# A change to a kernel

A Trainium2 kernel in raw Bass. Each change is traced through the code before it is run; then its result is given, and at the end why.

## The inputs

From the reference program:

~~~python
kernel_name = 'mk_vit_tower_d1_tok_img1024_r4_f737c2'
~~~

The reference program's inputs, by name, type and shape:

~~~text
x: float32 [16, 3, 256, 256]
L0_tok_scharr: float32 [2, 1, 3, 3]
L0_attn_w_in: float32 [1336, 256]
L0_attn_w_out: float32 [256, 512]
L0_attn_dt_bias: float32 [8]
L0_attn_D: float32 [8]
L0_ffn_shared_w1: float32 [1024, 256]
L0_ffn_shared_w2: float32 [256, 1024]
L0_ffn_experts_w1: float32 [8, 1024, 256]
L0_ffn_experts_w2: float32 [8, 256, 1024]
L0_ffn_gate_w: float32 [8, 256]
~~~

## The kernel

This version passes the check below. Parts that the changes do not touch are left out, as marked.

~~~python
import concourse.bass as bass
from concourse import mybir
from contextlib import ExitStack
import numpy as np
F32, F16, I32 = mybir.dt.float32, mybir.dt.float16, mybir.dt.int32
ACT = mybir.ActivationFunctionType
ALU = mybir.AluOpType
AX = mybir.AxisListType
P = 128
NIMG, W = 16, 256
NT = NIMG * W // P
NTOK = NIMG * W
NH, HD, R, NS = 8, 64, 32, 128
DI = NH * HD
NE, HID = 8, 1024
UNIT = 2 * HID * W // P
KC, HC = W // P, HID // P
NX = (2 * NTOK + NE * (P - 1)) // P
C_BR, C_CR, C_BN, C_CN = 0, 128, 256, 352
C_X, C_Z, C_M = 448, 960, 1472
NM = 3 * NH + R
WI = C_M + NM
K_ID, K_UP, K_UNI, K_S, K_IO, K_TI, K_PH, K_END = 0, 128, 384, 512, 896, 904, 1032, 1160
GRAY = (0.2989, 0.587, 0.114)
MAGIC = 1.5 * 2.0 ** 23
S_U, S_W = 64.0, 256.0
S_OG = 16.0
S_G, S_T = 256.0, 16.0
S_GATED = S_OG * 0.5 / (S_U * S_W)
S_Q = 256.0
S_FX, S_FW, S_FH = 64.0, 1024.0, 256.0
EPS = 1e-5
# ... lines 33 to 40 stand in the diff
        self.areas = [[a, 0] for a in areas]
    def take(self, n, dt):
        cols = n * (1 if dt == F16 else 2)
        cols += cols % 2
        for a in self.areas:
            if a[1] + cols <= a[0].shape[1]:
                v = a[0][:, a[1]:a[1] + cols]
                a[1] += cols
                return v if dt == F16 else v.bitcast(dt)
        raise MemoryError(f"no room for {cols * 2} bytes: {[x[0].shape[1] - x[1] for x in self.areas]}")
def build(nc, x, consts, taps, edge_taps, w_in, w_out, bias_row, d_row, w_gate, w_ffn, out, stop=None, dump=None):
    root = ExitStack()
    with root:
        ff = [root.enter_context(nc.sbuf_tensor(n, [P, (NE + 1) * UNIT], F16)) for n in ("ffn_hi", "ffn_lo")]
        scratch = root.enter_context(nc.sbuf_tensor("scratch", [P, 32000], F16))
        psum = [root.enter_context(nc.psum_tensor(f"bank{i}", [P, 512], F32)) for i in range(8)]
        h_dram = nc.dram_tensor("h_mid", (NTOK, W), F32).ap()
        xd = nc.dram_tensor("x_rows", (NTOK + -(-NX // NIMG) * NIMG * P, W), F32).ap()
        yd = nc.dram_tensor("y_rows", (NX * P, W), F32).ap()
        keep = Arena([scratch[:, 0:2600]])
        ident = keep.take(P, F32)
        logits = keep.take(NT * NE, F32)
        gate1, gate2 = keep.take(NT, F32), keep.take(NT, F32)
        slots = [keep.take(NT, I32) for _ in range(2)]
        yslots = [keep.take(NT, I32) for _ in range(2)]
        tile_expert = keep.take(NX, I32)
        iota_e = keep.take(NE, F32)
        tri = keep.take(P, F16)
        ones = keep.take(P, F16)
        rest = scratch[:, 2600:32000]
        mix = Arena([rest] + [f[:, NEARLY * UNIT:(NE + 1) * UNIT] for f in ff])
        m = dict(
            h_dram=h_dram, xd=xd, yd=yd, ident=ident, logits=logits, gates=(gate1, gate2), slots=slots,
            yslots=yslots, tile_expert=tile_expert, iota_e=iota_e, tri=tri, ones=ones, ff=ff, psum=psum, rest=rest)
        mixer_memory(mix, m)
        setup_block(nc, m, consts, taps, edge_taps, w_in, w_out, bias_row, d_row, w_gate)
        if stop == "setup":
            return
        mixer_block(nc, m, x, w_ffn)
        if stop == "mixer":
            return
        expert_block(nc, m, consts, w_ffn, out)
# ... lines 83 to 134 left out
def setup_block(nc, m, consts, taps, edge_taps, w_in, w_out, bias_row, d_row, w_gate):
    with ExitStack() as ctx:
        sem = lambda n: ctx.enter_context(nc.semaphore(n))
# ... lines 138 to 178 left out
        def _(dve):
# ... lines 180 to 194 left out
            for ch in range(2):
                for dx in range(3):
                    for dy in range(3):
# ... lines 198 to 201 left out
                        else:
                            dve.wait_ge(s_band, n)
                            nc.vector.scalar_tensor_tensor(bandf[:, ch, dx, :], shift, tap, bandf[:, ch, dx, :],
                                                           ALU.mult, ALU.add).then_inc(s_band, 1)
# ... lines 206 to 235 left out
def mixer_block(nc, m, x, w_ffn):
    with ExitStack() as ctx:
        sem = lambda n: ctx.enter_context(nc.semaphore(n))
# ... lines 239 to 263 left out
        s_cb, s_dec, s_mask, s_sc, s_mt, s_y = (sem(n) for n in (
# ... lines 265 to 275 left out
        def wait(eng, s, v):
            if not isinstance(v, int) or v > 0:
                eng.wait_ge(s, v)
# ... lines 279 to 283 left out
        def program(eng, pieces):
            def step(s, p):
                for name in ORDER:
                    if name not in pieces:
                        continue
                    ahead = {"A": 2, "B": 1, "C": 0, "D": -1}[STAGE.get(name, "B")]
                    if isinstance(s, int) and not 0 <= s + ahead < NIMG:
                        continue
                    pieces[name](s + ahead, (p + ahead) % 2)
            for s in range(-2, 3):
                step(s, s % 2)
            with eng.Fori(1, NIMG // 2 - 2) as j:
                step(2 * j + 1, 1)
                step(2 * j + 2, 0)
            for s in range(NIMG - 3, NIMG + 1):
                step(s, s % 2)
# ... lines 300 to 302 left out
        def _(sp):
            n_fill = -(-NX // NIMG)
            fill = m["xd"][NTOK:NTOK + NIMG * n_fill * P, :].rearrange("(n p) w -> p n w", p=P)
            def image(b):
                sp.dma_start(m["ximg"].rearrange("p c m w -> p (c m) w"),
                             x[bass.ds(b * 768, 768), :].rearrange("(n p) w -> p n w", p=P)).then_inc(s_x, 16)
            def slice_(b):
                sp.dma_start(m["stage"], w_ffn[:, bass.ds(b * n_stage, n_stage)]).then_inc(s_wst, 16)
            def grey(b, p):
# ... lines 312 to 314 left out
                for mt, row in ((0, 0), (1, P - 1)):
                    for q in range(3):
                        src = m["grey"][q % 2][row:row + 1, 1 - mt, 0:W]
                        win = bass.AP(src.tensor, src.offset, [list(src.ap[0]), [1, 3], [1, W]])
                        sp.dma_start(m["halo"][32 * q:32 * q + 3, mt, :], win).then_inc(s_halo, 16)
                if not (isinstance(b, int) and b + 1 >= NIMG):
                    image(b + 1)
            def w(b, p):
                wait(sp, s_w2, b + 1)
                alone(sp)
                if not (isinstance(b, int) and b + 1 >= NIMG):
# ... lines 326 to 332 left out
            def t3(b, p):
                sp.dma_start(fill[:, bass.ds(b * n_fill, n_fill), :],
# ... lines 335 to 337 left out
                row = lambda d: d[bass.ds(b * 2 * P, 2 * P), :].rearrange("(m p) w -> p m w", p=P)
# ... lines 339 to 347 left out
        def _(act):
# ... lines 349 to 370 left out
            def w(b, p):
                act.wait_ge(s_wst, 16 * (b + 1))
                A(m["ff"][0][:, bass.ds(b * n_stage, n_stage)], m["stage"], ACT.Copy, scale=S_FW).then_inc(s_w1, 1)
# ... lines 374 to 439 left out
        def _(pool):
            g = nc.gpsimd
            def rstd(mv, rs, s_in, s_mid, s_out, b):
                pool.wait_ge(s_in, b + 1)
                alone(pool)
                g.tensor_scalar(rs, mv[:, :, 1:2], EPS, None, ALU.add).then_inc(s_mid, 1)
                pool.wait_ge(s_mid, b + 1)
                g.tensor_tensor(rs, rs, m["halfs"].rearrange("p (m o) -> p m o", m=2), ALU.pow).then_inc(s_out, 1)
# ... lines 448 to 451 left out
            def xg(b, p):
                pool.wait_ge(s_gam, b + 1)
                wait(pool, s_y, NH * (b - 1))
# ... lines 455 to 475 left out
            def pair(j):
                def k(b, p):
                    for i in range(2):
# ... lines 479 to 482 left out
                        g.affine_select(out=v, in_=v, compare_op=ALU.is_ge, fill=0.0, base=0,
# ... lines 484 to 489 left out
        def _(dve):
            v = nc.vector
            STT, TS, TT = v.scalar_tensor_tensor, v.tensor_scalar, v.tensor_tensor
# ... lines 493 to 502 left out
            def normed(src, dst, mv, rs, s_r, s_out, b):
                dve.wait_ge(s_r, b + 1)
                for mt in range(2):
                    TS(dst[:, mt, :], src[:, mt, :], mv[:, mt, 0:1], rs[:, mt, :], ALU.subtract,
                       ALU.mult).then_inc(s_out, 1)
            nw = lambda s, b: dve.wait_ge(s, b + 1)
            inv = 1.0 / (S_U * S_W)
            def grey(b, p):
                nw(s_g0, b)
                STT(m["greyf"], m["ximg"][:, 1], GRAY[1], m["greyf"], ALU.mult, ALU.add).then_inc(s_g1, 1)
                nw(s_g1, b)
                STT(m["greyf"], m["ximg"][:, 2], GRAY[2], m["greyf"], ALU.mult, ALU.add).then_inc(s_grey, 1)
                nw(s_yh, b)
                STT(m["grey"][1][:, :, 1:W + 1], m["greyf"], S_G, m["grey"][0][:, :, 1:W + 1], ALU.mult,
                    ALU.subtract).then_inc(s_yl, 1)
            def ln1(b, p):
                for mt in range(2):
                    dve.wait_ge(s_abs, 2 * b + mt + 1)
                    TT(m["absb"][:, mt, 0], m["absb"][:, mt, 0], m["absb"][:, mt, 1], ALU.add).then_inc(s_edge, 1)
# ... lines 522 to 526 left out
            def uT(b, p):
                nw(s_uh, b)
                STT(m["uT"][1], R2[:, :].rearrange("p (k t) -> p k t", k=KC), S_U, m["uT"][0], ALU.mult,
                    ALU.subtract).then_inc(s_ul, 1)
            def w(b, p):
                nw(s_w1, b)
                at = bass.ds(b * n_stage, n_stage)
                STT(m["ff"][1][:, at], m["stage"], S_FW, m["ff"][0][:, at], ALU.mult, ALU.subtract).then_inc(s_w2, 1)
            def pa(b, p):
# ... lines 536 to 538 left out
                STT(m["mi"], R3[:, 384:384 + 2 * NM].rearrange("p (m n) -> p m n", m=2), inv,
                    m["bias_row"].rearrange("p (o n) -> p o n", o=1).to_broadcast([P, 2, NM]),
                    ALU.mult, ALU.add).then_inc(s_mi, 1)
                nw(s_mi, b)
                nw(s_ln, b)
                STT(m["sp"], m["mi"][:, :, 0:2 * NH], 0.0, m["ln"], ALU.max, ALU.add).then_inc(s_sp, 1)
                nw(s_sp, b)
                dt = m["sp"][:, :, 0:NH]
                STT(m["pd"], m["sp"][:, :, NH:2 * NH], 1e-4, dt, ALU.max, ALU.mult).then_inc(s_pd, 1)
            def pb(b, p):
# ... lines 549 to 560 left out
                STT(m["pc"][p][1], m["pd"], S_Q, m["pc"][p][0], ALU.mult, ALU.subtract).then_inc(s_pl, 1)
                nw(s_tt, b)
                TS(m["tr"], m["ttr"], 0.5, 0.5, ALU.mult, ALU.add).then_inc(s_tr, 1)
# ... lines 564 to 572 left out
            def pc(b, p):
                nw(s_qh, b)
                STT(m["qs"][1], m["qf"], S_Q / 2, m["qs"][0], ALU.mult, ALU.subtract).then_inc(s_ql, 1)
# ... lines 576 to 581 left out
            def z(mt):
                def piece(b, p):
                    dve.wait_ge(s_tz, 2 * b + mt + 1)
                    wait(dve, s_og, 2 * (b - 1))
                    STT(m["sz"][p][:, mt], m["tz"], 1.0, R2[:, :], ALU.add, ALU.mult).then_inc(s_sz, 1)
                return piece
            def cg(b, p):
# ... lines 589 to 592 left out
                STT(m["g0"][p][1], R3[:, 0:384], 1.0, m["g0"][p][0], ALU.mult, ALU.subtract).then_inc(s_gl, 1)
            def th(b, p):
# ... lines 595 to 598 left out
                for i, bk in ((0, R0), (1, R1)):
                    TS(t3[:, i], bk[:, :], MAGIC * S_Q, -MAGIC * S_Q, ALU.add, ALU.add).then_inc(s_rnd, 1)
# ... lines 601 to 609 left out
            def xi(b, p):
                dve.wait_ge(s_xb, 2 * b + 2)
                dve.wait_ge(s_xg, 2 * b + 2)
                TT(m["xin"][p], m["xin"][p], m["xprev"], ALU.add).then_inc(s_xin, 1)
            def pair(j):
                def k(b, p):
                    for i in range(2):
# ... lines 617 to 619 left out
                        wait(dve, s_y, n - 1)
                        TT(m["mt"][i], G[i][:, 0:384], m["dec"][i], ALU.mult).then_inc(s_mt, 1)
                return k
            def half(b, p, hh):
                cols = slice(hh * W, (hh + 1) * W)
                dve.wait_ge(s_y, NH * b + 4 * hh + 4)
# ... lines 626 to 629 left out
                TT(m["og"][:, :, cols], y, m["xs"][p][:, :, cols], ALU.add).then_inc(s_yd, 1)
                dve.wait_ge(s_yd, 2 * b + hh + 1)
                TT(m["og"][:, :, cols], m["og"][:, :, cols], m["sz"][p][:, :, cols], ALU.mult).then_inc(s_og, 1)
            def t1(b, p):
                for mt in range(2):
                    dve.wait_ge(s_oh, 2 * b + mt + 1)
                    STT(m["ogT"][1][:, mt], (YB, CB)[mt][:, :].rearrange("p (c t) -> p c t", c=4), S_GATED,
                        m["ogT"][0][:, mt], ALU.mult, ALU.subtract).then_inc(s_ol, 1)
            def t2(b, p):
# ... lines 639 to 641 left out
                STT(m["hout"], R3[:, :].rearrange("p (m w) -> p m w", m=2), 1.0 / (S_OG * S_W), m["h0"][p],
                    ALU.mult, ALU.add).then_inc(s_h, 1)
# ... lines 644 to 649 left out
            def lg(b, p):
                dve.wait_ge(s_lg, b + 1)
                v.tensor_copy(m["logits"][:, bass.ds(b * 2 * NE, 2 * NE)], R1[:, 0:2 * NE]).then_inc(s_lgc, 1)
# ... lines 653 to 656 left out
        def _(pe):
            mm = nc.tensor.matmul
            wi, wo, uT = m["wi"], m["wo"], m["uT"]
            def conv(b, p):
# ... lines 661 to 663 left out
                if isinstance(b, int) and b == 1:
# ... lines 665 to 745 left out
            def score_y(b, p, hd):
# ... lines 747 to 753 left out
                mm(o1, mt_[:, W:384], xin[:, 1, :], start=False, stop=True, skip_group_check=True).then_inc(s_y, 1)
            def pair(j):
                def k(b, p):
                    pc, cum = m["pc"][p], m["cum_t"]
                    if j == 0:
# ... lines 759 to 763 left out
                        pe.wait_ge(s_abs, min(2 * b + 4, 2 * NIMG) if isinstance(b, int) else 2 * b + 4)
# ... lines 765 to 805 left out
            def t2(b, p):
                ahead = min(b + 2, NIMG) if isinstance(b, int) else b + 2
# ... lines 808 to 815 left out
            def t3(b, p):
                pe.wait_ge(s_xn, 2 * b + 2)
                pe.wait_ge(s_bncn, min(b + 3, NIMG) if isinstance(b, int) else b + 3)
                if isinstance(b, int) and b + 3 > NIMG:
# ... lines 820 to 835 left out
def route_memory(a, m):
    e3 = lambda ap: ap.rearrange("p (t e) -> p t e", e=NE)
    rt = {n: e3(a.take(NT * NE, F32)) for n in ("eq", "cand", "l2", "hot1", "hot2", "tot", "incl", "pos")}
    rt["L"] = e3(m["logits"])
    rt["chosen"] = a.take(NT * NE, F16)
    rt.update({n: a.take(NT, F32) for n in ("m1", "m2", "i1", "i2", "gap", "egap", "den", "slot1", "slot2", "ones32")})
    rt.update({n: a.take(NE, F32) for n in ("n_tiles", "ends", "off")})
    rt["tile_no"], rt["n_past"] = a.take(NX, F32), a.take(NX, F32)
    rt["past"] = a.take(NX * NE, F32).rearrange("p (t e) -> p t e", e=NE)
    rt["count"] = 0
    return rt
def _col(ap):
    return ap.rearrange("p (t o) -> p t o", o=1).to_broadcast([P, NT, NE])
# ... lines 849 to 854 left out
def argmax(nc, dve, rt, m, s_step, src, best, where, hot):
# ... lines 856 to 858 left out
    chain(dve, rt, s_step, v.scalar_tensor_tensor(rt["cand"], rt["eq"], -float(NE), _row(m["iota_e"]).to_broadcast([P, NT, NE]),
                                                  ALU.mult, ALU.add))
    chain(dve, rt, s_step, v.tensor_reduce(where, rt["cand"], AX.X, ALU.min))
    chain(dve, rt, s_step, v.tensor_tensor(hot, rt["cand"], _col(where), ALU.is_equal))
def route_first(nc, dve, rt, m, s_step):
    argmax(nc, dve, rt, m, s_step, rt["L"], rt["m1"], rt["i1"], rt["hot1"])
    chain(dve, rt, s_step, nc.vector.scalar_tensor_tensor(rt["l2"], rt["hot1"], -1e30, rt["L"], ALU.mult, ALU.add))
def route_second(nc, dve, rt, m, s_step, s_diff, s_chosen):
    v = nc.vector
    argmax(nc, dve, rt, m, s_step, rt["l2"], rt["m2"], rt["i2"], rt["hot2"])
    v.tensor_tensor(rt["gap"], rt["m2"], rt["m1"], ALU.subtract).then_inc(s_diff, 1)
    v.tensor_tensor(rt["chosen"].rearrange("p (t e) -> p t e", e=NE), rt["hot1"], rt["hot2"], ALU.add).then_inc(s_chosen, 1)
    chain(dve, rt, s_step, v.memset(rt["ones32"], 1.0))
def route_gates(nc, dve, rt, m, s_step, s_exp):
    v = nc.vector
    g1, g2 = m["gates"]
    dve.wait_ge(s_exp, 1)
    chain(dve, rt, s_step, v.tensor_scalar(rt["den"], rt["egap"], 1.0, None, ALU.add))
    chain(dve, rt, s_step, v.reciprocal(g1, rt["den"]))
    chain(dve, rt, s_step, v.tensor_tensor(g2, rt["egap"], g1, ALU.mult))
def route_ranks(nc, dve, rt, m, s_step, s_sums, PRE, TOT):
    v = nc.vector
    psum3 = lambda bank: bank[:, 0:NT * NE].rearrange("p (t e) -> p t e", e=NE)
    dve.wait_ge(s_sums, 1)
    chain(dve, rt, s_step, v.tensor_copy(rt["tot"], psum3(TOT)))
    for e in range(NE):
        last = v.tensor_tensor_scan(rt["incl"][:, :, e], rt["ones32"], rt["tot"][:, :, e], 0.0, ALU.mult, ALU.add)
    chain(dve, rt, s_step, last)
    chain(dve, rt, s_step, v.tensor_tensor(rt["pos"], rt["incl"], rt["tot"], ALU.subtract))
    chain(dve, rt, s_step, v.tensor_tensor(rt["pos"], psum3(PRE), rt["pos"], ALU.add))
def route_offsets(nc, dve, rt, m, s_step):
    v = nc.vector
    chain(dve, rt, s_step, v.tensor_scalar(rt["n_tiles"], rt["incl"][:, NT - 1, :], 1.0 / P, (P - 1) / (2.0 * P), ALU.mult,
                                           ALU.add))
    chain(dve, rt, s_step, v.tensor_scalar(rt["n_tiles"], rt["n_tiles"], MAGIC, -MAGIC, ALU.add, ALU.add))
    chain(dve, rt, s_step, v.tensor_tensor_scan(rt["ends"], rt["ones32"][:, 0:NE], rt["n_tiles"], 0.0, ALU.mult, ALU.add))
    chain(dve, rt, s_step, v.tensor_tensor(rt["off"], rt["ends"], rt["n_tiles"], ALU.subtract))
    chain(dve, rt, s_step, v.scalar_tensor_tensor(rt["pos"], _row(rt["off"]).to_broadcast([P, NT, NE]), float(P), rt["pos"],
                                                  ALU.mult, ALU.add))
def route_slots(nc, dve, rt, m, s_step, s_slots):
    v = nc.vector
    for i, hot in enumerate((rt["hot1"], rt["hot2"])):
        slot = rt[f"slot{i + 1}"]
        chain(dve, rt, s_step, v.tensor_tensor(rt["cand"], hot, rt["pos"], ALU.mult))
        chain(dve, rt, s_step, v.tensor_reduce(slot, rt["cand"], AX.X, ALU.add))
        chain(dve, rt, s_step, v.tensor_copy(m["yslots"][i], slot))
        chain(dve, rt, s_step, v.tensor_scalar(slot, slot, float(NTOK), None, ALU.add))
        last = v.tensor_copy(m["slots"][i], slot)
        if i == 0:
            chain(dve, rt, s_step, last)
    last.then_inc(s_slots, 1)
def route_table(nc, dve, rt, m, s_step, s_ti, s_table):
    v = nc.vector
    dve.wait_ge(s_ti, 16)
    chain(dve, rt, s_step, v.tensor_tensor(rt["past"], rt["tile_no"].rearrange("p (t o) -> p t o", o=1).to_broadcast([P, NX, NE]),
                                           _row(rt["ends"]).to_broadcast([P, NX, NE]), ALU.is_ge))
    chain(dve, rt, s_step, v.tensor_reduce(rt["n_past"], rt["past"], AX.X, ALU.add))
    chain(dve, rt, s_step, v.tensor_scalar(rt["n_past"], rt["n_past"], NE - 1.0, None, ALU.min))
    chain(dve, rt, s_step, v.tensor_scalar(rt["n_past"], rt["n_past"], float(UNIT), float(UNIT), ALU.mult, ALU.add))
    v.tensor_copy(m["tile_expert"][:, 0:NX], rt["n_past"]).then_inc(s_table, 1)
def expert_block(nc, m, consts, w_ffn, out):
    with ExitStack() as ctx:
        sem = lambda n: ctx.enter_context(nc.semaphore(n))
        n_all = NT + NX
        S1, S2 = NFIRST, NFIRST + NX
        n_w = NRES * UNIT // NSPLIT
        s_x = [sem(f"x_tile_in{r}") for r in range(4)]
        s_hb = [sem(f"h_tile_in_then_base_stored{r}") for r in range(4)]
        s_xsc = [sem(f"x_to_scatter_in{r}") for r in range(RSC)]
        s_scat = [sem(f"x_scattered{r}") for r in range(RSC)]
        s_base = [sem(f"base_in{r}") for r in range(RG)]
        s_wst = [sem(f"late_weights_in{r}") for r in range(2)]
        s_ys = [sem(f"y_stored{r}") for r in range(2)]
        s_g = [sem(f"rows_in{r}") for r in range(RG)]
        s_tx, s_xh, s_xl = sem("xT_psum"), sem("xT_hi"), sem("xT_lo")
        s_l1, s_silu = sem("hidden_psum"), sem("hidden_silu")
        s_th, s_hh, s_hl = sem("hiddenT_psum"), sem("hiddenT_hi"), sem("hiddenT_lo")
        s_l2, s_y = sem("y_psum"), sem("y_sbuf")
        s_wh, s_wl = sem("late_hi"), sem("late_lo")
        s_c1, s_c2 = sem("first_added"), sem("second_added")
        s_out = [sem(f"out_stored{r}") for r in range(RG)]
        s_ti, s_step, s_diff, s_exp, s_chosen, s_sums, s_slots, s_table = (sem(n) for n in (
            "tile_numbers_in", "route_step", "logit_gap", "gap_exp", "chosen", "rank_sums", "slots_known", "table_known"))
        s_on = sem("ffn_waits_parted")
        a = Arena([m["rest"]])
        xt = [a.take(W, F32) for _ in range(4)]
        xT = [[a.take(W, F16).rearrange("p (k t) -> p k t", k=KC) for _ in range(2)] for _ in range(2)]
        hs = [a.take(512, F32) for _ in range(2)]
        hT = [[a.take(HID, F16).rearrange("p (c t) -> p c t", c=HC) for _ in range(2)] for _ in range(2)]
        ysb = [a.take(W, F32) for _ in range(2)]
        hb = [a.take(W, F32) for _ in range(4)]
# ... lines 950 to 955 stand in the diff
        H, TX, Y, HT = m["psum"][0:2], m["psum"][2], m["psum"][3], m["psum"][4:6]
        PRE, TOT = m["psum"][6], m["psum"][7]
        ff = m["ff"]
        late0 = NEARLY * UNIT
        inv1, inv2 = 1.0 / (S_FX * S_FW), 1.0 / (S_FH * S_FW)
        def wait(eng, s, v):
            if not isinstance(v, int) or v > 0:
# ... lines 963 to 968 stand in the diff
            a, b = max(1, -(-lo // 4)), hi // 4
            for i in range(lo, min(4 * a, hi)):
                step(i, i % 4)
            if b > a:
                with eng.Fori(a, b) as j:
                    for r in range(4):
                        step(4 * j + r, r)
            for i in range(max(4 * b, 4 * a), hi):
                step(i, i % 4)
        block = ctx.enter_context(nc.Block(name="experts"))
        @block.sync
        def _(sp):
            def load(i, r, row):
                wait(sp, s_tx, i - 3)
                if not isinstance(i, int):
# ... lines 984 to 990 stand in the diff
                sp.wait_ge(s_y, (t if t < NFIRST else t + NX) + 1)
                sp.dma_start(m["h_dram"][t * P:(t + 1) * P, :], hb[t % 4]).then_inc(s_hb[t % 4], 16)
            def slice_(k):
                if k >= 2:
                    sp.wait_ge(s_wl, k - 1)
                at = late0 + k * n_w
                sp.dma_start(stage[k % 2], w_ffn[:, at:at + n_w]).then_inc(s_wst[k % 2], 16)
            def to_scatter(t):
                if t >= RSC:
                    sp.wait_ge(s_scat[t % RSC], 32 * (t // RSC))
                sp.dma_start(xsc[t % RSC], m["xd"][t * P:(t + 1) * P, :]).then_inc(s_xsc[t % RSC], 16)
            def sorted_(i, r):
                load(i, r, i * P + (NTOK - S1 * P))
                wait(sp, s_y, i - 2)
                alone(sp)
                sp.dma_start(m["yd"][bass.ds((i - 3 - S1) * P, P), :], ysb[(r + 1) % 2]).then_inc(s_ys[(r + 1) % 2], 16)
            load(0, 0, 0)
            h_tile(0, 0, 0)
            slice_(0)
            for i in range(1, 4):
                load(i, i, i * P)
                h_tile(i, i, i)
            slice_(1)
            sp.dma_start(rt["tile_no"], consts[:, K_TI:K_TI + NX]).then_inc(s_ti, 16)
            for t in range(RSC):
                to_scatter(t)
            t_sc, k = RSC, 2
            for i in range(4, S1):
                load(i, i % 4, i * P)
                base_store(i - 4)
                h_tile(i, i % 4, i)
# ... lines 1022 to 1028 stand in the diff
            while k < NSPLIT:
                slice_(k)
                k += 1
            for t in range(t_sc, NT):
                to_scatter(t)
            for r_ in range(RSC):
                sp.wait_ge(s_scat[r_], 32 * (NT // RSC))
            for i in range(S1, S1 + 4):
                load(i, i % 4, (i - S1) * P + NTOK)
                base_store(i - 4)
                h_tile(i, i % 4, i)
            sp.wait_ge(s_y, S1 + 1)
            sp.dma_start(m["yd"][0:P, :], ysb[S1 % 2]).then_inc(s_ys[S1 % 2], 16)
            tiles(sp, sorted_, S1 + 4, S2)
            for i in range(S2, S2 + 3):
                load(i, i % 4, (i - NX) * P)
                sp.wait_ge(s_y, i - 2)
# ... lines 1046 to 1058 stand in the diff
            pool.wait_ge(s_slots, 1)
            for t in range(NT):
                pool.wait_ge(s_xsc[t % RSC], 16 * (t // RSC + 1))
                for k in range(2):
                    pool.indirect_dma_start(m["xd"], ix(m["slots"][k], t), xsc[t % RSC], None).then_inc(s_scat[t % RSC], 16)
            for r_ in range(2):
                pool.wait_ge(s_ys[r_], 16 * ((NX + 1 - r_) // 2))
            pool.wait_ge(s_wl, NSPLIT)
            pool.wait_ge(s_table, 1)
            for r_ in range(RSC):
                pool.wait_ge(s_scat[r_], 32 * (NT // RSC))
# ... lines 1070 to 1076 stand in the diff
        def _(act):
            A = nc.scalar.activation
            def x_hi(i, r):
                wait(act, s_tx, i + 1)
                A(xT[r % 2][0], TX[:, 0:W].rearrange("p (k t) -> p k t", k=KC), ACT.Copy, scale=S_FX).then_inc(s_xh, 1)
            def step(i, r):
                for n in range(2):
                    wait(act, s_l1, 2 * i + n + 1)
                    wait(act, s_th, 2 * i + n - 1 if isinstance(i, int) else 2 * i + (n - 1))
                    A(hs[n], H[n][:, :], ACT.Silu, scale=inv1).then_inc(s_silu, 1)
                if not isinstance(i, int) or i + 1 < n_all:
                    x_hi(i + 1, (r + 1) % 4)
                for n in range(2):
                    wait(act, s_th, 2 * i + n + 1)
                    wait(act, s_l2, i - 1)
                    A(hT[r % 2][0][:, 4 * n:4 * n + 4, :], HT[n][:, :].rearrange("p (c t) -> p c t", c=4), ACT.Copy,
                      scale=S_FH).then_inc(s_hh, 1)
            def splitting(i, r):
                step(i, r)
                k = i - 2
                wait(act, s_wst[r % 2], 8 * uses(k, r, 2))
                A(ff[0][:, bass.ds(k * n_w + late0, n_w)], stage[r % 2], ACT.Copy, scale=S_FW).then_inc(s_wh, 1)
            def base_load(t, slot):
                wait(act, s_hb[slot], 8 * uses(t, slot, 4))
                alone(act)
                act.dma_start(base[slot], m["h_dram"][bass.ds(t * P, P), :]).then_inc(s_base[slot], 16)
# ... lines 1103 to 1115 stand in the diff
            act.wait_ge(s_diff, 1)
            A(rt["egap"], rt["gap"], ACT.Exp).then_inc(s_exp, 1)
            tiles(act, splitting, 2, S1)
            tiles(act, step, S1, C0)
            act.wait_ge(s_wl, NSPLIT)
            act.wait_ge(s_table, 1)
            for r_ in range(RSC):
                act.wait_ge(s_scat[r_], 32 * (NT // RSC))
# ... lines 1124 to 1131 stand in the diff
        @block.vector
        def _(dve):
            v = nc.vector
            STT = v.scalar_tensor_tensor
            def x_lo(i, r):
                wait(dve, s_xh, i + 1)
                STT(xT[r % 2][1], TX[:, 0:W].rearrange("p (k t) -> p k t", k=KC), S_FX, xT[r % 2][0], ALU.mult,
                    ALU.subtract).then_inc(s_xl, 1)
            def h_lo(i, r):
                for n in range(2):
                    wait(dve, s_hh, 2 * i + n + 1)
                    c = slice(4 * n, 4 * n + 4)
# ... lines 1144 to 1150 stand in the diff
                wait(dve, s_l2, i + 1)
                wait(dve, s_ys[r % 2], 8 * uses(i - 2 - S1, r, 2))
                v.tensor_scalar(ysb[r % 2], Y[:, 0:W], inv2, None, ALU.mult).then_inc(s_y, 1)
            def split(i, r):
                k = i - 2
                wait(dve, s_wh, k + 1)
                at = bass.ds(k * n_w + late0, n_w)
                STT(ff[1][:, at], stage[r % 2], S_FW, ff[0][:, at], ALU.mult, ALU.subtract).then_inc(s_wl, 1)
            def splitting(i, r):
                x_lo(i + 1, (r + 1) % 4)
                y_shared(i - 1, i - 1, (r + 3) % 4)
                h_lo(i, r)
                split(i, r)
            def sorted_(i, r):
# ... lines 1165 to 1216 stand in the diff
                if isinstance(i, int) and not S1 <= i < S2:
                    return 0
                return pe.value_load(m["tile_expert"][0:1, bass.ds(i - S1, 1)], min_val=0, max_val=NE * UNIT)
            def tx(i, r):
                wait(pe, s_x[r], 4 * uses(i, r, 4))
                wait(pe, s_xl, i)
                for k in range(KC):
                    last = nc.tensor.transpose(TX[:, k * P:(k + 1) * P], xt[r][:, k * P:(k + 1) * P], m["ident"])
                last.then_inc(s_tx, 1)
            def l1(i, r, u):
                wait(pe, s_xl, i + 1)
                for n in range(2):
                    wait(pe, s_silu, 2 * i + n - 1 if isinstance(i, int) else 2 * i + (n - 1))
                    for k in range(KC):
                        w = [f[:, bass.ds(u + (k * HID + n * 512), 512)] for f in ff]
                        last = split3(nc.tensor, H[n][:, :], [t[:, k, :] for t in xT[r % 2]], w, k == 0, k == KC - 1)
                    last.then_inc(s_l1, 1)
            def l2(i, r, u):
                wait(pe, s_hl, 2 * i + 2)
                wait(pe, s_y, i)
                for c in range(HC):
                    w = [f[:, bass.ds(u + (KC * HID + c * W), W)] for f in ff]
                    last = split3(nc.tensor, Y[:, 0:W], [t[:, c, :] for t in hT[r % 2]], w, c == 0, c == HC - 1)
                last.then_inc(s_l2, 1)
            def th(i, r):
                for n in range(2):
                    wait(pe, s_silu, 2 * i + n + 1)
                    wait(pe, s_hl, 2 * i + n - 1 if isinstance(i, int) else 2 * i + (n - 1))
                    for c in range(4):
                        last = nc.tensor.transpose(HT[n][:, c * P:(c + 1) * P], hs[n][:, c * P:(c + 1) * P], m["ident"])
                    last.then_inc(s_th, 1)
            def shared(i, r):
                l1(i, r, 0)
                if not isinstance(i, int) or i + 1 < n_all:
                    tx(i + 1, (r + 1) % 4)
                if not isinstance(i, int) or i > 0:
                    l2(i - 1, (r + 3) % 4, 0)
                th(i, r)
            def sorted_(i, r):
                l1(i, r, unit_of(i))
                tx(i + 1, (r + 1) % 4)
# ... lines 1258 to 1269 stand in the diff
            tiles(pe, sorted_, S1 + 1, S2)
            sorted_(S2, S2 % 4)
            tiles(pe, shared, S2 + 1, n_all)
            l2(n_all - 1, (n_all - 1) % 4, 0)
def _constants():
    c = np.zeros((P, K_END), np.float32)
    i = np.arange(P)
    c[i, K_ID + i] = 1
    c[:, K_UP:K_UP + P] = i[:, None] <= i[None, :]
    c[:, K_UP + P:K_UP + W] = 1
    c[:, K_UNI:K_UNI + P] = i[:, None] < i[None, :]
    for dy in range(3):
        c[:, K_S + dy * P:K_S + (dy + 1) * P] = (i[:, None] == i[None, :] + dy - 1)
    c[:, K_IO:K_IO + NE] = np.arange(NE)
    c[:, K_TI:K_TI + P] = np.arange(P)
    c[:, K_PH:K_PH + P] = np.where((i // R) % 2 == 0, 0.25 * S_Q, 0.0)
    return c
def kernel(x, L0_tok_scharr, L0_attn_w_in, L0_attn_w_out, L0_attn_dt_bias, L0_attn_D, L0_ffn_shared_w1,
           L0_ffn_shared_w2, L0_ffn_experts_w1, L0_ffn_experts_w2, L0_ffn_gate_w):
    import concourse.bacc as _bacc
    from concourse.bass_utils import run_bass_kernel_spmd as _run
    asc = np.ascontiguousarray
    chunks = lambda wt: wt.reshape(-1, P, wt.shape[1]).transpose(1, 0, 2).reshape(P, -1)
    wi = np.asarray(L0_attn_w_in).T
    z, xx, B, C, dt, dA, tr, ang = np.split(wi, np.cumsum([DI, DI, NS, NS, NH, NH, NH]), axis=1)
    cols = [B[:, :R]] * 4 + [C[:, :R]] * 4 + [B[:, R:], C[:, R:], xx, z, dt, dA, tr, ang]
    w1 = [L0_ffn_shared_w1, *np.asarray(L0_ffn_experts_w1)]
    w2 = [L0_ffn_shared_w2, *np.asarray(L0_ffn_experts_w2)]
    ffn = []
    for a, b in zip(w1, w2):
        ffn += [chunks(np.asarray(a).T), chunks(np.asarray(b).T)]
    zeros = np.zeros(NM - NH, np.float32)
    arrays = {
        "x": asc(np.asarray(x).reshape(-1, W)),
        "consts": _constants(),
        "taps": asc(np.asarray(L0_tok_scharr).reshape(-1)),
        "edge_taps": asc(np.asarray(L0_tok_scharr)[:, 0, [2, 0], :].transpose(2, 1, 0).reshape(3, 4)),
        "w_in": asc(chunks(np.concatenate(cols, axis=1))),
        "w_out": asc(chunks(np.asarray(L0_attn_w_out).T)),
        "bias_row": asc(np.concatenate([np.asarray(L0_attn_dt_bias), zeros])),
        "d_row": asc(np.asarray(L0_attn_D)),
# ... lines 1311 to 1320 left out
~~~

## The check

Each version is built for the chip and then run in the instruction-level simulator with its race detector on. The run must end, and the outputs must be finite and agree with the reference within bounds. A version can fail by a data race, a semaphore race, a deadlock, NaN or inf, wrong values, a read of memory that it has not written, or a refusal by the build. The simulator fills memory that was never written with NaN and refuses most reads of bytes that still belong to an earlier tile.

## Change 1, to the kernel above

~~~diff
--- before.py
+++ after.py
@@ -33,8 +33,9 @@
 TWO_PI = 6.2831845
 NRES = 5
 NFIRST, NSPLIT = 18, 16
-C0 = NFIRST + NX + 2
+C0 = NFIRST + NX + 1
 RSC, RG = 4, 4
+NBASE = 22
 NEARLY = 1 + NE - NRES
 class Arena:
     def __init__(self, areas):
@@ -950,6 +951,7 @@
         used = a.areas[0][1]
         late = Arena([m["rest"][:, used:]])
         base, rows1, rows2 = ([late.take(W, F32) for _ in range(RG)] for _ in range(3))
+        total = [late.take(W, F32) for _ in range(RG)]
         stage = [a.take(n_w, F32) for _ in range(2)]
         xsc = [a.take(W, F32) for _ in range(RSC)]
         rt = route_memory(a, m)
@@ -963,6 +965,11 @@
                 eng.wait_ge(s, v)
         def alone(eng):
             eng.sem_inc(s_on, 1)
+        def sums_at(i):
+            if i == n_all - 1:
+                return range(NT - 2, NT)
+            return [t for t in range(3 * (i - C0), 3 * (i - C0) + 3) if t <= i - NX - 1] if 2 * i <= 3 * C0 - NX - 3 else \
+                range(i - NX - 1, i - NX)
         def uses(i, r, n):
             return i + (n - r % n)
         def tiles(eng, step, lo, hi):
@@ -984,7 +991,7 @@
                     alone(sp)
                 sp.dma_start(xt[r], m["xd"][bass.ds(row, P), :]).then_inc(s_x[r], 16)
             def h_tile(u, r, t):
-                if u >= 4:
+                if 4 <= u < NBASE + 4:
                     sp.wait_ge(s_hb[r], 32 * (u // 4))
                 sp.dma_start(hb[r], m["h_dram"][t * P:(t + 1) * P, :]).then_inc(s_hb[r], 16)
             def base_store(t):
@@ -1022,7 +1029,7 @@
                 if k < NSPLIT:
                     slice_(k)
                     k += 1
-                for _ in range(3 if i >= 9 else 0):
+                for _ in range(3 if i >= 5 else 0):
                     if t_sc < NT:
                         to_scatter(t_sc)
                         t_sc += 1
@@ -1046,13 +1053,16 @@
                 sp.dma_start(m["yd"][(i - 3 - S1) * P:(i - 2 - S1) * P, :], ysb[(i - 3) % 2]).then_inc(s_ys[(i - 3) % 2], 16)
             for t in range(NFIRST + 3, NT):
                 load(t + NX, (t + NX) % 4, t * P)
-                if t >= NFIRST + 4:
+                if NFIRST + 4 <= t < NBASE + 4:
                     base_store(t - 4)
                     h_tile(t, t % 4, t)
-            for t in range(NT - 4, NT):
-                base_store(t)
-            for r_ in range(4):
-                sp.wait_ge(s_hb[r_], 32 * (NT // 4))
+                if t >= NT - 2:
+                    u = t - (NT - 2) + NBASE + 4
+                    sp.wait_ge(s_c1, u - 3)
+                    h_tile(u, u % 4, u)
+            for u in range(NBASE + 6, NT):
+                sp.wait_ge(s_c1, u - 3)
+                h_tile(u, u % 4, u)
         @block.gpsimd
         def _(pool):
             ix = lambda ap, t: bass.IndirectOffsetOnAxis(ap=ap[:, t:t + 1], axis=0)
@@ -1070,7 +1080,6 @@
             for t in range(NT):
                 if t >= RG:
                     pool.wait_ge(s_c2, t - RG + 1)
-                    pool.wait_ge(s_out[t % RG], 16 * (t // RG))
                 for rows, k in ((rows1, 0), (rows2, 1)):
                     pool.indirect_dma_start(rows[t % RG], None, m["yd"], ix(m["yslots"][k], t)).then_inc(s_g[t % RG], 16)
         @block.scalar
@@ -1103,13 +1112,13 @@
             def out_store(t, slot):
                 wait(act, s_c2, t + 1)
                 alone(act)
-                act.dma_start(out[bass.ds(t * P, P), :], rows2[slot]).then_inc(s_out[slot], 16)
-                if not isinstance(t, int) or t + RG < NT:
+                act.dma_start(out[bass.ds(t * P, P), :], total[slot]).then_inc(s_out[slot], 16)
+                if not isinstance(t, int) or t + RG < NBASE:
                     base_load(t + RG, slot)
             def storing(i, r):
                 step(i, r)
-                for q in range(2):
-                    out_store(2 * (i - C0 - 1) + q, (2 * ((r - C0 - 1) % 4) + q) % RG)
+                for q in range(3):
+                    out_store(3 * (i - C0 - 1) + q, (3 * ((r - C0 - 1) % 4) + q) % RG)
             x_hi(0, 0)
             step(0, 0)
             step(1, 1)
@@ -1124,8 +1133,13 @@
             for t in range(RG):
                 base_load(t, t)
             step(C0, C0 % 4)
-            tiles(act, storing, C0 + 1, n_all)
-            for t in range(2 * (n_all - C0 - 1), NT):
+            n3 = C0 + (NBASE - RG) // 3
+            tiles(act, storing, C0 + 1, n3 + 1)
+            for i in range(n3 + 1, n_all):
+                step(i, i % 4)
+                for t in sums_at(i - 1):
+                    out_store(t, t % RG)
+            for t in sums_at(n_all - 1):
                 out_store(t, t % RG)
             for r_ in range(RG):
                 act.wait_ge(s_out[r_], 16 * (NT // RG))
@@ -1144,7 +1158,8 @@
                     STT(hT[r % 2][1][:, c, :], HT[n][:, :].rearrange("p (c t) -> p c t", c=4), S_FH, hT[r % 2][0][:, c, :],
                         ALU.mult, ALU.subtract).then_inc(s_hl, 1)
             def y_shared(i, t, r):
-                wait(dve, s_hb[r], 8 * uses(t, r, 4) - 16)
+                kept = 16 * len(range(NBASE + (r - NBASE) % 4, t, 4)) if isinstance(t, int) else 0
+                wait(dve, s_hb[r], 8 * uses(t, r, 4) - (16 + kept))
                 wait(dve, s_l2, i + 1)
                 STT(hb[r], Y[:, 0:W], inv2, hb[r], ALU.mult, ALU.add).then_inc(s_y, 1)
             def y_sorted(i, r):
@@ -1165,52 +1180,62 @@
                 x_lo(i + 1, (r + 1) % 4)
                 y_sorted(i - 1, (r + 3) % 4)
                 h_lo(i, r)
-            def combine(t, slot):
+            def combine(t, slot, own):
                 g1, g2 = (g[:, bass.ds(t, 1)] for g in m["gates"])
                 wait(dve, s_g[slot], 32 // RG * (t + (RG - slot)))
+                STT(rows1[slot], rows1[slot], g1, own, ALU.mult, ALU.add).then_inc(s_c1, 1)
+                wait(dve, s_c1, t + 1)
+                wait(dve, s_out[slot], 16 // RG * (t + (-slot)))
+                STT(total[slot], rows2[slot], g2, rows1[slot], ALU.mult, ALU.add).then_inc(s_c2, 1)
+            def combine_stored(t, slot):
                 wait(dve, s_base[slot], 16 // RG * (t + (RG - slot)))
-                STT(rows1[slot], rows1[slot], g1, base[slot], ALU.mult, ALU.add).then_inc(s_c1, 1)
-                wait(dve, s_c1, t + 1)
-                STT(rows2[slot], rows2[slot], g2, rows1[slot], ALU.mult, ALU.add).then_inc(s_c2, 1)
+                combine(t, slot, base[slot])
             def ending(i, r):
                 x_lo(i + 1, (r + 1) % 4)
                 y_shared(i - 1, i - (NX + 1), (r - 1 - NX) % 4)
                 h_lo(i, r)
             def combining(i, r):
                 ending(i, r)
-                for q in range(2):
-                    combine(2 * (i - C0) + q, (2 * ((r - C0) % 4) + q) % RG)
+                for q in range(3):
+                    combine_stored(3 * (i - C0) + q, (3 * ((r - C0) % 4) + q) % RG)
             x_lo(0, 0)
+            route_first(nc, dve, rt, m, s_step)
             x_lo(1, 1)
             h_lo(0, 0)
-            route_first(nc, dve, rt, m, s_step)
+            route_second(nc, dve, rt, m, s_step, s_diff, s_chosen)
             x_lo(2, 2)
             y_shared(0, 0, 0)
             h_lo(1, 1)
-            route_second(nc, dve, rt, m, s_step, s_diff, s_chosen)
-            splitting(2, 2)
+            route_ranks(nc, dve, rt, m, s_step, s_sums, PRE, TOT)
+            x_lo(3, 3)
+            y_shared(1, 1, 1)
+            h_lo(2, 2)
+            route_offsets(nc, dve, rt, m, s_step)
+            route_slots(nc, dve, rt, m, s_step, s_slots)
+            split(2, 2)
+            splitting(3, 3)
             route_gates(nc, dve, rt, m, s_step, s_exp)
-            route_ranks(nc, dve, rt, m, s_step, s_sums, PRE, TOT)
-            splitting(3, 3)
-            route_offsets(nc, dve, rt, m, s_step)
             splitting(4, 0)
-            route_slots(nc, dve, rt, m, s_step, s_slots)
-            splitting(5, 1)
             route_table(nc, dve, rt, m, s_step, s_ti, s_table)
-            tiles(dve, splitting, 6, S1)
+            tiles(dve, splitting, 5, S1)
             x_lo(S1 + 1, (S1 + 1) % 4)
             y_shared(S1 - 1, S1 - 1, (S1 - 1) % 4)
             h_lo(S1, S1 % 4)
             tiles(dve, sorted_, S1 + 1, S2 + 1)
-            ending(S2 + 1, (S2 + 1) % 4)
-            tiles(dve, combining, C0, n_all - 1)
-            i = n_all - 1
-            y_shared(i - 1, i - 1 - NX, (i - 1 - NX) % 4)
-            h_lo(i, i % 4)
-            for t in range(2 * (i - C0), NT - 1):
-                combine(t, t % RG)
-            y_shared(i, NT - 1, (NT - 1) % 4)
-            combine(NT - 1, (NT - 1) % RG)
+            tiles(dve, combining, C0, C0 + NBASE // 3)
+            for i in range(C0 + NBASE // 3, n_all):
+                if i + 1 < n_all:
+                    x_lo(i + 1, (i + 1) % 4)
+                y_shared(i - 1, i - 1 - NX, (i - 1 - NX) % 4)
+                h_lo(i, i % 4)
+                for t in sums_at(i):
+                    if t == NT - 1:
+                        y_shared(i, t, t % 4)
+                    if t < NBASE:
+                        combine_stored(t, t % RG)
+                    else:
+                        dve.wait_ge(s_y, t + NX + 1)
+                        combine(t, t % RG, hb[t % 4])
         @block.tensor
         def _(pe):
             def unit_of(i):
@@ -1258,12 +1283,12 @@
                 l2(i - 1, (r + 3) % 4, unit_of(i - 1))
                 th(i, r)
             tx(0, 0)
-            for i in range(3):
-                shared(i, i)
+            shared(0, 0)
+            shared(1, 1)
             pe.wait_ge(s_chosen, 1)
             nc.tensor.matmul(PRE[:, 0:NT * NE], m["tri"], rt["chosen"], start=True, stop=True)
             nc.tensor.matmul(TOT[:, 0:NT * NE], m["ones"], rt["chosen"], start=True, stop=True).then_inc(s_sums, 1)
-            tiles(pe, shared, 3, S1)
+            tiles(pe, shared, 2, S1)
             pe.wait_ge(s_table, 1)
             pe.wait_ge(s_wl, NSPLIT)
             sorted_(S1, S1 % 4)
~~~

### Trace

1. The diff, hunk by hunk.
- Constants: `C0` falls by one, `NBASE = 22` is new.
- Memory: `total`, four F32 tiles of W, is taken from `late`.
- `sums_at(i)`: a new schedule of token tiles.
- SP: the `h_tile` guard, scatter loads from i>=5, a new tail with `s_c1` waits; the last four `base_store`s and the final `s_hb` waits go.
- Pool: the `s_out` wait before gathers goes.
- ACT: `out_store` sends `total`, three per step; base loads stop at NBASE; new tail.
- DVE: `y_shared` threshold with `kept`, `combine(t, slot, own)`, routing pieces moved earlier, three combines per step, unrolled tail.
- PE: rank matmuls move in front of `shared(2)`.

2. Numbers. NT=32, NTOK=4096, NX=9208//128=71, S1=18, S2=89, n_all=103, UNIT=4096, n_w=5*4096/16=1280. C0=90, which equals S2+1, so removing `ending(S2 + 1, ...)` loses no step: `sorted_` covers 19..89 and `combining` starts at 90.

3. Space and aliasing of `total`. In F16 columns, `a` uses up to hb: 2048+1024+2048+4096+1024+2048=12288. `late` then takes 6144+2048=8192, together 20480 of 29400. Relative to `used`, `total` lies at 6144..8192. The twins are stage 0..5120, xsc 5120..7168, `eq` 7168..7680, `cand` 7680..8192. So `total` covers xsc[2], xsc[3], `eq` and `cand`, and stops exactly at `l2`. Could a scatter still read xsc? `combine` first waits `s_g`, and Pool issues gathers only after `s_scat[r_] >= 32 * (NT // RSC)`. `cand` is last read by `chain(dve, rt, s_step, v.tensor_reduce(slot, ...))` on DVE itself, steps before. Closed for both.

4. Does `sums_at` cover each tile once? Its first branch holds while 2i <= 270-71-3=196, so i<=98. i=96 gives 18,19,20; 97 gives 21,22,23; 98 gives 24,25,26 (limit 26); 99: 27; 100: 28; 101: 29; 102: 30,31. `tiles(dve, combining, 90, 97)` handles 0..20, with 90,91 static, 92..95 in the loop and 96 static. Slot `(3*((r-C0)%4)+q)%4` equals t%4. All 32 tiles appear once.

5. ACT side. `n3`=96, so `tiles(act, storing, 91, 97)` stores t=3(i-91)+q, 0..17, each followed by a base load of t+4, at most 21. Trips 92..95 give t=3..14, whose t+4 stays below NBASE, so the load there is right. The unrolled steps 97..102 take `sums_at(i - 1)`, 18..29, then 30,31. Base loads cover 0..21. Final `s_out` of 128 per slot is met.

6. hb counts. Stores happen for 0..13 in the early loop, 14..17 next, 18..21 at t=22..25. Loads cover 0..25, then u=26,27 at t=30,31, then 28..31. Slot 2: stored tiles 2,6,10,14,18 give 160; `h_tile(22)` waits 32*5=160. `y_shared` of 22 waits 176; of 26: 208-16=192=160+16+16; of 30: 240-32=208. Slot 0: tile 24 waits 208=192+16, tile 28 waits 240-16=224. Slot 1: first kept is 22+3=25; slot 3: 23. Loop trips 92..95 handle t=20..23, for which `kept` is 0, which is correct. Closed.

7. Can `h_tile(26)` overwrite hb[2] early? It waits `s_c1 >= 23`, raised by the STT of combine(22), which is the read of hb[2]. That one is preceded by `dve.wait_ge(s_y, 94)`, so y_shared(93, 22) has finished. No base store exists for tile 22. The same holds at u=31 with `s_c1 >= 28`, combine(27). For kept tiles the combine sees its own y: t=26 at step 98 waits s_y 98, raised by y_shared(97, 26) just before. t=31 waits 103, after `y_shared(i, t, t % 4)`.

8. Does SP block something DVE needs? At t=30 SP issues load(101), then waits for combine(22), in DVE step 97. That step needs x up to tile 98, loaded at t=27. h_tile(26) is needed at step 98; load(102) comes next and is needed at step 101. h_tile(28) waits combine(24), step 98, needed at 100; h_tile(30) waits combine(26), step 98, needed at 102; h_tile(31) waits combine(27), step 99, needed at 102. Earlier, base_store(21) waits s_y 93, made in step 93, after load(96). No cycle.

9. First combines. combine(0) sits at the end of DVE step 90 and needs gathers, hence the store of y(88). SP makes it at i=91 after `s_y >= 89`, met in DVE step 89, and load(91) needs only s_tx 88. ACT issues base loads 0..3 before step(90). No cycle.

10. ACT/DVE interplay. Combine t waits `16 // RG * (t + (-slot))`, which is 16*(t//4): store t-4 landed. In step i the largest t-4 is 3(i-91)+1, stored in ACT step i, which needs c2 from DVE step i-1 and ACT's own `step(i)`. That needs th(i), whose s_hl threshold is h_lo(i-1), and tx(i+1), which needs x_lo(i); both precede. Base loads in ACT step i reach 3(i-90)+3, above the 3(i-90)+2 required. Tail: combine(24..26) at step 98 needs stores 20,21,22, made in ACT steps 97 and 98; combine(31) needs store 27, ACT step 100. base_load(21) waits s_hb[1] 8*24=192, met by six pairs.

11. Pool without the `s_out` wait: gathers overwrite rows1 and rows2, and the store now reads `total`. `s_c2 >= t-3` means the last reader of both rows of t-4 finished. The removed wait is moved to `total`'s writer.

12. Routing order. PE: shared(0), shared(1), wait `s_chosen`. DVE reaches route_second after h_lo(0), which needs th(0) only. route_ranks waits `s_sums` after x_lo(2), y_shared(0), h_lo(1), all fed by shared(1). Then x_lo(3), y_shared(1), h_lo(2) come from shared(2); split(2,2) completes what splitting(2) held. Exp waits `s_diff` after ACT step(1); `s_exp` is awaited after splitting(3). `ones32` is set in route_second before the scans. `tiles(dve, splitting, 5, S1)` follows 4.

13. Earlier scatters. At i=5 SP's to_scatter(4) waits `s_scat[0] >= 32`, which needs `s_slots`. DVE gets there with x tiles 0..3 and h tiles 0,1. Before it, slice_(2) waits s_wl 1 and slice_(3) waits 2: split(3) needs x_lo(4), already loaded at i=4. Both are satisfied. Thirteen trips of three exceed 28. The scatter count per slot stays 8 pairs, 256.

14. End of SP without the final `s_hb` waits. Base stores are each awaited by a base load; the last h loads are awaited by `y_shared`. Nothing is left unobserved.

15. Weighing: no fault found. The riskiest new access is the refill of hb[t%4] for tiles 26..31, closed by `sp.wait_ge(s_c1, u - 3)`, with the reduced `s_hb` thresholds matching by count. Next is `total` over xsc, closed by the scatter waits before the gathers. The forecast is that the version passes.

Verdict before the run: it passes the check (chance of passing: 90 in 100).

### Result

The version passed the check.

## Why change 1 passed

A near version deadlocked:

~~~text
DeadlockException: Deadlock detected!
simulate(): machine quiescent with 7 timeline(s) still parked — deadlock:
  Core 0: DVE waits for ACT, ACT waits for PE, PE waits for SP, SP waits for DVE.
  The program has branches, so an instruction said to be still to come may never run.
  Core 0: DVE is stuck at I-7935 (TensorScalarPtr, kernel.py:1148): xT_hi (Sem230) is 98 and must be >= 99. ACT I-7161 (Activation, kernel.py:1086) would add 1, but ACT is stuck at it; 4 more instructions would add to it.
[cut]
~~~

From that version to this one:

~~~diff
--- before.py
+++ after.py
@@ -1054,10 +1054,14 @@
             for t in range(NFIRST + 3, NT):
                 load(t + NX, (t + NX) % 4, t * P)
-                if t >= NFIRST + 4:
-                    if t - 4 < NBASE:
-                        base_store(t - 4)
-                    else:
-                        sp.wait_ge(s_c1, t - 3)
+                if NFIRST + 4 <= t < NBASE + 4:
+                    base_store(t - 4)
                     h_tile(t, t % 4, t)
+                if t >= NT - 2:
+                    u = t - (NT - 2) + NBASE + 4
+                    sp.wait_ge(s_c1, u - 3)
+                    h_tile(u, u % 4, u)
+            for u in range(NBASE + 6, NT):
+                sp.wait_ge(s_c1, u - 3)
+                h_tile(u, u % 4, u)
         @block.gpsimd
         def _(pool):
~~~

The place most easily broken is the SP tail, where refilling `hb` for the tiles kept out of DRAM waits on DVE, while DVE needs x tiles that SP has yet to load. `h_tile(26)` waits `s_c1` >= 23, the first STT of combine(22). That combine sits in DVE step 97, which begins with `x_lo(98)`.

The near version waited at t = 26, right after `load(97)`, so `load(98)` at t = 27 stood behind the wait. Its message fits: DVE needs `xT_hi` >= 99 and has 98, which is `x_lo(98)`; ACT is at `x_hi(98)`, with four more to come (99 to 102). ACT waits for PE's `tx(98)`, PE likely for the x tile from SP, and SP for DVE.

Here `if t >= NT - 2:` holds the first such wait back until `load(101)` is issued, and the second until `load(102)`. `s_c1` 23 and 24 then need x only up to tile 98. The later waits, 25 to 28, need combines of steps 98 and 99, so x up to 100, already issued. The refills still come in time: tile 26 is read in step 98, tile 31 in step 102.

The rule comes from the code and the message: SP's program blocks at a wait, so nothing behind it is issued.

The trace in hindsight. Step 8 decided it: it put combine(22) in DVE step 97, found that this step needs x tile 98 loaded at t = 27, and saw the first `s_c1` wait only at t = 30. It did not say that a wait at t = 26 would close a cycle; the near version's run shows that. Step 7 gave the other half, that `s_c1` orders the refill behind the read of `hb`. The run found no race in the refills or in `total` over `xsc` and the routing scratch, and no deadlock in the three-way combines or the earlier routing. The chip was not run.

To carry over. When a load queue gains a wait on a later consumer, find the step that raises the semaphore, list every load that step and its prefetch need, and check that each is issued before the wait. Then check that the delayed refill still precedes its first reader.
